# A change to a kernel

A Trainium2 kernel in raw Bass. Each change is traced through the code before it is run; then its result is given, and at the end why.

## The inputs

From the reference program:

~~~python
kernel_name = 'mk_xattn_ffn_d2_seqx_r8_9327f2'
~~~

The reference program's inputs, by name, type and shape:

~~~text
x: float32 [128, 64, 128]
ctx_1024: float32 [128, 64, 128]
L0_xattn_Wq: float32 [128, 128]
L0_xattn_bq: float32 [128]
L0_xattn_Wo: float32 [128, 128]
L0_xattn_bo: float32 [128]
L0_ffn_centroids: float32 [64, 128]
L0_ffn_expert_biases: float32 [64]
L0_ffn_Ws_up: float32 [128, 64]
L0_ffn_Ws_down: float32 [64, 128]
L0_ffn_W_up: float32 [64, 128, 64]
L0_ffn_W_down: float32 [64, 64, 128]
L1_xattn_Wq: float32 [128, 128]
L1_xattn_bq: float32 [128]
L1_xattn_Wk: float32 [128, 128]
L1_xattn_bk: float32 [128]
L1_xattn_Wv: float32 [128, 128]
L1_xattn_bv: float32 [128]
L1_xattn_Wo: float32 [128, 128]
L1_xattn_bo: float32 [128]
L1_ffn_weight: float32 [128, 128]
L1_ffn_ln_gamma: float32 [128]
L1_ffn_ln_beta: float32 [128]
~~~

## The kernel

This version passes the check below. Parts that the changes do not touch are left out, as marked.

~~~python
from contextlib import ExitStack
import numpy as np
import concourse.bass as bass
from concourse import mybir
F32 = mybir.dt.float32
F32R = mybir.dt.float32r
BF16 = mybir.dt.bfloat16
F16 = mybir.dt.float16
I32 = mybir.dt.int32
ALU = mybir.AluOpType
ACT = mybir.ActivationFunctionType
AX = mybir.AxisListType
P = 128
S = 64
# ... lines 15 to 18 left out
E = 64
FH = 64
PAIRS = E // 2 + 1
# ... lines 22 to 26 left out
def at_least(eng, sem, value):
    if isinstance(value, int) and value <= 0:
        return
    eng.wait_ge(sem, value)
def wait_apart(eng, sem, value, idle):
    at_least(eng, sem, value)
    if not isinstance(value, int):
        eng.sem_inc(idle, 1)
# ... lines 35 to 43 left out
def live(t, lag, count):
    return not isinstance(t, int) or 0 <= t - lag < count
def in_order(stages, count):
    def step(t, r):
        for stage, lag in stages:
            if live(t, lag, count):
                stage(t - lag, (r - lag) % 4)
    return step
def setup(nc, cst, dram, sem):
# ... lines 53 to 56 left out
    with ExitStack() as mem:
# ... lines 58 to 82 left out
        with nc.Block() as block:
# ... lines 84 to 87 left out
            def _(sp):
                with nc.allow_non_contiguous_dma("biases by column, 128 words each"):
                    for dst, src in loads:
                        sp.dma_start(dst, src).then_inc(landed, 16)
                    sp.wait_ge(zeroed, 1)
                    for dst, src in spectral_loads:
                        sp.dma_start(dst, src).then_inc(landed, 16)
            @block.vector
            def _(dve):
# ... lines 97 to 103 left out
                nc.vector.tensor_copy(bqB[:], cst["bqc"][:].to_broadcast([P, P])).then_inc(made, 1)
                dve.wait_ge(bias, 1)
                nc.vector.tensor_copy(cst["centT"][:], pbias[:, P:P + E]).then_inc(done, 1)
# ... lines 107 to 112 left out
                nc.vector.tensor_scalar(cst["beta"][:], pbias[:, 256:257], 1.0 / (D * D), None, ALU.mult).then_inc(w_chain, 1)
# ... lines 114 to 118 left out
                nc.vector.tensor_scalar(cst["wt"][:], wt_raw[:], wabs[:], 1.5 * 2 ** 23, ALU.mult, ALU.add).then_inc(w_chain, 1)
                dve.wait_ge(w_chain, 5)
                nc.vector.tensor_scalar(cst["wt"][:], cst["wt"][:], 1.5 * 2 ** 23, 1.0, ALU.subtract, ALU.min).then_inc(w_chain, 1)
# ... lines 122 to 128 left out
                nc.tensor.transpose(pbias[:, P:P + E], cent[:], cst["ident"][0:E, 0:E])
# ... lines 130 to 132 left out
                    ins = nc.tensor.transpose(pw[:, k, :], w1[:, k, :], cst["ident"][:])
# ... lines 134 to 137 left out
def attention(nc, cst, dram, x, ctxT, x_res, sem, n_tiles=TILES):
# ... lines 139 to 141 left out
    with ExitStack() as mem:
        def sb(name, shape, dt=F32):
            return mem.enter_context(nc.sbuf_tensor(name, shape, dt))
        def psum(name, shape, dt=F32):
            return mem.enter_context(nc.psum_tensor(name, shape, dt))
# ... lines 147 to 197 left out
        idle = {e: sem(f"a_idle_{e}") for e in ("dve", "sp", "pool")}
        def expand(eng, ops, t, r, b):
            at_least(eng, split_out, t + 1)
            at_least(eng, scored, t - 1)
            ops.tensor_tensor(kx[:, r % 2, b], kT[:, r % 2, b, :].unsqueeze(1).to_broadcast([P, 8, S]),
                              cst["hmask"][:].unsqueeze(2).to_broadcast([P, 8, S]), ALU.mult).then_inc(keys[b], 1)
        with nc.Block() as block:
            @block.sync
            def _(sp):
                def step(t, r):
                    if not live(t, 0, n_tiles):
                        return
                    wait_apart(sp, projected, t - 3, idle["sp"])
                    wait_apart(sp, stats, 2 * (t - 3), idle["sp"])
                    sp.dma_start(x_res[:, bass.ds(t, 1), :], x[bass.ds(t, 1)].rearrange("a p d -> p a d")).then_inc(loaded[r], 16)
                    sp.dma_start(xcT[:, r, 1, :], ctxT[:, bass.ds(t * P, P)]).then_inc(loaded[r], 16)
                    if isinstance(t, int) and t in weight_loads:
                        at_least(sp, raw_padded, 1)
                        for dst, src in weight_loads[t]:
                            sp.dma_start(dst, src).then_inc(raw_landed, 16)
                weight_loads = {
                    5: [(raw[:, 0, 0:E // 2 * P].rearrange("p (e f) -> p e f", f=FH), dram["W_up"].rearrange("e d f -> d e f"))],
                    8: [(raw[64 * k:64 * k + 64, 1, 0:E // 2 * P].rearrange("f (j d) -> f j d", d=D),
                         dram["W_down"].rearrange("(j k) f d -> k f j d", k=2)[k]) for k in range(2)],
                    9: [(raw[:, 0, E // 2 * P:E // 2 * P + FH], dram["Ws_up"]), (raw[0:FH, 1, E // 2 * P:], dram["Ws_down"])],
                }
                pipeline(sp, n_tiles, peeled, 4, step)
                sp.wait_ge(raw_landed, 16 * 5)
            @block.vector
            def _(dve):
                def stats_of(t, r):
                    at_least(dve, loaded[r], t // 4 * 32 + 32 if isinstance(t, int) else (t - r) * 8 + 32)
                    wait_apart(dve, rstd_done, 2 * (t - 1), idle["dve"])
                    nc.vector.bn_stats(st[:, r % 2, :], x_res[:, bass.ds(t, 1), :]).then_inc(stats, 1)
                def aggregate(t, r):
                    wait_apart(dve, stats, 2 * t + 1, idle["dve"])
                    nc.vector.bn_aggr(mv[:, r % 2, :], st[:, r % 2, :]).then_inc(stats, 1)
                def norm(t, r):
                    at_least(dve, rstd_done, 2 * t + 2)
                    at_least(dve, turned, t - 1)
                    nc.vector.tensor_scalar(xn[:, r % 2, :], x_res[:, bass.ds(t, 1), :], mv[:, r % 2, 0:1],
                                            rstd[:, r % 2, :], ALU.subtract, ALU.mult).then_inc(normed, 1)
# ... lines 240 to 242 left out
                def shift(t, r):
                    at_least(dve, maxed, t + 1)
                    at_least(dve, p_turned, t - 1)
                    nc.vector.tensor_tensor(prob[:, r % 2], ps[:], mx[:, r % 2, :].unsqueeze(2).to_broadcast([P, H, S]),
                                            ALU.subtract).then_inc(shifted, 1)
# ... lines 248 to 252 left out
                def scale_out(t, r):
                    at_least(dve, recip, t + 1)
                    at_least(dve, o_turned, t - 1)
                    nc.vector.tensor_tensor(o[:, r % 2], po[:, :, 0:8], rden[:, r % 2, :].unsqueeze(2).to_broadcast([P, H, HD]),
                                            ALU.mult).then_inc(scaled, 1)
# ... lines 258 to 266 left out
            def _(pool):
                nc.gpsimd.memset(raw[:, :, E // 2 * P:], 0.0).then_inc(raw_padded, 1)
# ... lines 269 to 273 left out
                def low_part(t, k):
                    cols = bass.ds((t // 4 - peeled // 4) * piece, piece)
                    wait_apart(pool, high, t // 2 + k + 1, idle["pool"])
                    nc.gpsimd.tensor_tensor(cst[("wul", "wdl")[k]][:, cols], raw[:, k, cols],
                                            cst[("wuh", "wdh")[k]][:, cols].bitcast(F32), ALU.subtract)
                def step(t, r):
                    if live(t, 2, n_tiles):
                        expand(pool, nc.gpsimd, t - 2, (r - 2) % 4, 1)
                    if live(t, 0, n_tiles):
                        at_least(pool, stats, 2 * t + 2)
                        wait_apart(pool, normed, t - 1, idle["pool"])
                        nc.gpsimd.tensor_scalar(ve[:, r % 2, :], mv[:, r % 2, 1:2], 1e-5, None, ALU.add).then_inc(rstd_done, 1)
                        at_least(pool, rstd_done, 2 * t + 1)
                        nc.gpsimd.tensor_tensor(rstd[:, r % 2, :], ve[:, r % 2, :], cst["mhalf"][:], ALU.pow).then_inc(rstd_done, 1)
                    if live(t, 1, n_tiles):
                        at_least(pool, normed, t)
                        nc.gpsimd.tensor_tensor(x_res[:, bass.ds(t - 1, 1), :], x_res[:, bass.ds(t - 1, 1), :],
                                                cst["boe"][:].unsqueeze(1), ALU.add).then_inc(biased, 1)
                    if not isinstance(t, int) and r % 2 == 1:
                        low_part(t - r, r // 2)
                pipeline(pool, n_tiles, peeled, 4, step)
            @block.scalar
            def _(act):
                act.wait_ge(preset, 3)
                def probs_out(t, r):
                    at_least(act, p_turned, t + 1)
                    at_least(act, weighed, t - 1)
                    nc.scalar.copy(pT[:, r % 2], ppT[:]).then_inc(p_out, 1)
                def turned_copy(t, r):
                    at_least(act, turned, t + 1)
                    at_least(act, projected, t - 3)
                    nc.scalar.copy(xcT[:, r % 4, 0, :], pt_in[:, 0, :]).then_inc(turned_out, 1)
                def o_copy(t, r):
                    at_least(act, o_turned, t + 1)
                    at_least(act, wo_done, t - 1)
                    nc.scalar.copy(oT[:, r % 2], pb[:, 0, :]).then_inc(o_out, 1)
                def split(t, r):
# ... lines 311 to 318 left out
                    for b in range(2):
                        for d in range(2):
                            ins = nc.scalar.copy(vx[64 * d:64 * d + 64, r % 4, :, b, d, 0:8],
# ... lines 322 to 327 left out
                def high_part(t, k):
                    if isinstance(t, int) or k % 2:
# ... lines 330 to 333 left out
                    nc.scalar.copy(cst[("wuh", "wdh")[k // 2]][:, cols], raw[:, k // 2, cols]).then_inc(high, 1)
                order = ((exponent, 4), (turned_copy, 1), (o_copy, 6), (probs_out, 4), (split, 1), (high_part, 0))
                pipeline(act, n_tiles, peeled, 4, in_order(order, n_tiles))
            @block.tensor
            def _(pe):
# ... lines 339 to 353 left out
                def turn_probs(t, r):
                    at_least(pe, exped, t + 1)
                    at_least(pe, p_out, t)
                    for j in range(8):
                        ins = nc.tensor.transpose(ppT[:, j, :], prob[:, r % 2, 2 * j:2 * j + 2].rearrange("p a k -> p (a k)"),
                                                  cst["ident"][:])
                    ins.then_inc(p_turned, 1)
                def turn_in(t, r):
                    at_least(pe, normed, t + 1)
                    at_least(pe, turned_out, t)
                    nc.tensor.transpose(pt_in[:, 0, :], xn[:, r % 2, :], cst["ident"][:]).then_inc(turned, 1)
                def turn_o(t, r):
                    at_least(pe, scaled, t + 1)
                    at_least(pe, added, t)
                    nc.tensor.transpose(pb[:, 0, :], o[:, r % 2].rearrange("p h d -> p (h d)"), cst["ident"][:]).then_inc(o_turned, 1)
                def project(t, r):
                    at_least(pe, turned_out, t + 1)
                    at_least(pe, loaded[r % 4], (t // 4) * 32 + 32 if isinstance(t, int) else (t - r % 4) * 8 + 32)
# ... lines 372 to 385 left out
                order = ((scores, 3), (turn_in, 1), (weigh, 5), (turn_o, 6), (turn_probs, 4), (project, 1), (out_project, 6))
                pipeline(pe, n_tiles, peeled, 4, in_order(order, n_tiles))
def experts(nc, cst, dram, x_res, y_mean, y_rstd, sem, chunks=TILES // 4):
    turns = chunks * PAIRS
    with ExitStack() as mem:
        def sb(name, shape, dt=F32):
            return mem.enter_context(nc.sbuf_tensor(name, shape, dt))
        def psum(name, shape, dt=F32):
            return mem.enter_context(nc.psum_tensor(name, shape, dt))
        sel = sb("e_sel", [P, (PAIRS - 1) * P], F16)
# ... lines 396 to 412 left out
        aff = sb("r_aff", [P, 4, E])
        th = sb("r_th", [P, 4, E])
        biased = sb("r_biased", [P, 4, E])
        m8 = sb("r_m8", [P, 4, TOP])
        rep = sb("r_rep", [P, 4, E])
        chosen = sb("r_chosen", [P, 4, E])
        uv = sb("r_uv", [P, 2, 4, E])
        den = sb("r_den", [P, 4, E])
        gate = sb("r_gate", [P, 4, E])
        w_all = sb("r_w_all", [P, 4, E])
        w_top = sb("r_w_top", [P, 4, E])
        wsum = sb("r_wsum", [P, 4])
# ... lines 425 to 438 stand in the diff
        gate_done = sem("e_gate")
        silued = sem("e_silu")
        gated = sem("e_gated")
        m_high = sem("e_m_high")
        m_low = sem("e_m_low")
        down_done = sem("e_down")
        y_out = sem("e_y_out")
        y_turned = sem("e_y_turned")
        y_added = sem("e_y_added")
# ... lines 448 to 454 stand in the diff
        normed = sem("r_normed")
        turned = sem("r_turned")
        turned_out = sem("r_turned_out")
        affine = sem("r_affine")
        aff_out = sem("r_aff_out")
        biased_done = sem("r_biased_done")
        top = sem("r_top")
        marked = sem("r_marked")
        compared = sem("r_compared")
        powers = sem("r_powers")
        summed = sem("r_summed")
        inverted = sem("r_inverted")
        weighed = sem("r_weighed")
        added_up = sem("r_added_up")
        normaliser = sem("r_normaliser")
# ... lines 470 to 475 stand in the diff
                step(n, n, lambda lag, n=n: (n - lag) // PAIRS)
            with eng.Fori(1, turns // unroll) as g:
                for r in range(unroll):
                    step(g * unroll + r, r, lambda lag, g=g, r=r: g * 2 + (r - lag) // PAIRS)
            for n in range(turns, turns + 9):
                step(n, n % unroll, lambda lag, n=n: (n - lag) // PAIRS)
        padded = sem("e_padded")
        with nc.Block() as block:
            @block.gpsimd
            def _(pool):
                nc.gpsimd.memset(x_res[:, TILES:TILES + 4, :], 0.0).then_inc(padded, 1)
                pool.wait_ge(padded, 1)
                def after(semaphore, value):
                    wait_apart(pool, semaphore, value, idle["pool"])
                def y_root(c):
                    after(y_stats, 2 * c - 2)
                    nc.gpsimd.tensor_scalar(y_ve[:], y_mv[:, :, 1:2], 1e-5, None, ALU.add).then_inc(y_eps, 1)
                    nc.gpsimd.tensor_tensor(y_mean[:, bass.ds((c - 2) * 4, 4)], y_mv[:, :, 0], cst["ones"][:, 0:4],
                                            ALU.mult).then_inc(y_rooted, 1)
                    after(y_eps, c - 1)
                    nc.gpsimd.tensor_tensor(y_rstd[:, bass.ds((c - 2) * 4, 4)], y_ve[:, :, 0], cst["mhalf"][:].to_broadcast([P, 4]),
                                            ALU.pow).then_inc(y_rooted, 1)
                def route(c):
                    after(stats, 2 * c + 2)
                    nc.gpsimd.tensor_scalar(ve[:], mv[:, :, 1], 1e-5, None, ALU.add).then_inc(rstd_done, 1)
                    after(rstd_done, 2 * c + 1)
                    nc.gpsimd.tensor_tensor(rstd[:], ve[:], cst["mhalf"][:].to_broadcast([P, 4]), ALU.pow).then_inc(rstd_done, 1)
                    nc.gpsimd.tensor_tensor(xc[:], x_res[:, bass.ds(c * 4, 4), :], mv[:, :, 0:1].to_broadcast([P, 4, D]),
                                            ALU.subtract).then_inc(centred, 1)
                    after(rstd_done, 2 * c + 2)
                    after(centred, c + 1)
                    nc.gpsimd.tensor_tensor(xn[:], xc[:], rstd[:].unsqueeze(2).to_broadcast([P, 4, D]), ALU.mult).then_inc(normed, 1)
                    if not isinstance(c, int) or c >= 2:
                        y_root(c)
                    after(aff_out, c + 1)
                    nc.gpsimd.tensor_tensor(biased[:], aff[:], cst["eb"][:].unsqueeze(1).to_broadcast([P, 4, E]), ALU.add).then_inc(biased_done, 1)
                    nc.gpsimd.tensor_scalar(uv[:, 0], th[:], 1.0, None, ALU.add)
                    nc.gpsimd.tensor_scalar(uv[:, 1], th[:], -1.0, 1.0, ALU.mult, ALU.add).then_inc(powers, 1)
                    for k in range(2):
                        after(powers, 3 * c + 1 + k)
                        nc.gpsimd.tensor_tensor(uv[:], uv[:], uv[:], ALU.mult).then_inc(powers, 1)
                    after(powers, 3 * c + 3)
                    nc.gpsimd.tensor_tensor(den[:], uv[:, 0], uv[:, 1], ALU.add).then_inc(summed, 1)
                    after(inverted, c + 1)
                    nc.gpsimd.tensor_tensor(w_all[:], uv[:, 0], gate[:], ALU.mult).then_inc(weighed, 1)
                    after(compared, c + 1)
                    after(weighed, 2 * c + 1)
# ... lines 523 to 532 stand in the diff
                    route(c)
                y_root(chunks + 1)
# ... lines 535 to 540 stand in the diff
                    for j in range(4):
                        ins = nc.vector.bn_stats(st[:, j, :], x_res[:, bass.ds(c * 4 + j, 1), :])
                    ins.then_inc(stats, 1)
                def aggregate(c, b):
                    wait_apart(dve, stats, 2 * c + 1, idle["dve"])
                    for j in range(4):
                        ins = nc.vector.bn_aggr(mv[:, j, :], st[:, j, :])
                    ins.then_inc(stats, 1)
                def y_stats_of(c, b):
                    if isinstance(c, int) and c < 2:
                        return
                    wait_apart(dve, y_added, c - 1, idle["dve"])
                    wait_apart(dve, y_rooted, 2 * (c - 2), idle["dve"])
# ... lines 554 to 556 left out
                def y_aggregate(c, b):
                    if isinstance(c, int) and c < 2:
                        return
                    wait_apart(dve, y_stats, 2 * c - 3, idle["dve"])
# ... lines 561 to 563 left out
                def low_part(c, b):
                    at_least(dve, turned_out, c + 1)
                    nc.vector.tensor_tensor(xl[:, b, :], xs[:].rearrange("p j t -> p (j t)"), xh[:, b, :].bitcast(F32),
                                            ALU.subtract).then_inc(x_low, 1)
                def top_of(c, b):
                    wait_apart(dve, biased_done, c + 1, idle["dve"])
# ... lines 570 to 572 left out
                def mark(tiles):
                    def do(c, b):
                        wait_apart(dve, top, c + 1, idle["dve"])
# ... lines 576 to 584 left out
                def invert(tile):
                    def do(c, b):
                        wait_apart(dve, summed, c + 1, idle["dve"])
                        ins = nc.vector.reciprocal(gate[:, tile, :], den[:, tile, :])
                        if tile == 3:
                            ins.then_inc(inverted, 1)
                    return do
                def add_up(c, b):
                    wait_apart(dve, weighed, 2 * c + 2, idle["dve"])
                    nc.vector.tensor_reduce(wsum[:], w_top[:], AX.X, ALU.add).then_inc(added_up, 1)
                def add_eps(c, b):
                    wait_apart(dve, added_up, 2 * c + 1, idle["dve"])
                    nc.vector.tensor_scalar(wsum_e[:], wsum[:], 1e-8, None, ALU.add).then_inc(added_up, 1)
# ... lines 598 to 606 stand in the diff
                        for route_step in route.values():
                            route_step(0, 0)
                    if live(n, 0, turns):
# ... lines 610 to 618 stand in the diff
                    if live(n, 1, turns):
                        at_least(dve, m_high, n)
                        at_least(dve, down_done, n - 3)
                        nc.vector.tensor_tensor(ml[:, (r - 1) % 3, :], m[:, (r - 1) % 3, :], mh[:, (r - 1) % 3, :].bitcast(F32),
                                                ALU.subtract).then_inc(m_low, 1)
                    if live(n, 0, turns) and r % PAIRS in route:
                        route[r % PAIRS](chunk(0) + 1, (r // PAIRS + 1) % 2)
                    if live(n, 8, turns) and (r - 8) % PAIRS == PAIRS - 1:
                        c = chunk(8)
                        at_least(dve, y_turned, c + 1)
                        nc.vector.tensor_tensor(x_res[:, bass.ds(c * 4, 4), :], x_res[:, bass.ds(c * 4, 4), :], pt[:],
                                                ALU.add).then_inc(y_added, 1)
                drive(dve, step)
                y_stats_of(chunks + 1, 0)
                y_aggregate(chunks + 1, 0)
            @block.scalar
            def _(act):
                def turned_copy(c, b):
                    at_least(act, turned, c + 1)
                    nc.scalar.copy(xs[:], pt[:])
                def high_part(c, b):
                    at_least(act, up_done, (c - 1) * PAIRS)
                    nc.scalar.copy(xh[:, b, :], pt[:].rearrange("p j t -> p (j t)")).then_inc(turned_out, 1)
                def affinities(c, b):
                    at_least(act, affine, c + 1)
                    nc.scalar.copy(aff[:], pt_aff)
# ... lines 645 to 652 stand in the diff
                            route_step(0, 0)
                    if live(n, 0, turns):
                        at_least(act, up_done, n + 1)
                        at_least(act, gated, n - 2)
                        nc.scalar.activation(s[:, r % 3, :], pu[r % 3][:], ACT.Silu).then_inc(silued, 1)
                    if live(n, 1, turns):
                        at_least(act, gated, n)
                        at_least(act, down_done, n - 3)
                        nc.scalar.copy(mh[:, (r - 1) % 3, :], m[:, (r - 1) % 3, :]).then_inc(m_high, 1)
                    if live(n, 0, turns) and r % PAIRS in route:
                        route[r % PAIRS](chunk(0) + 1, (r // PAIRS + 1) % 2)
                    if live(n, 4, turns) and (r - 4) % PAIRS == PAIRS - 1:
                        c = chunk(4)
                        at_least(act, down_done, (c + 1) * PAIRS)
                        at_least(act, y_turned, c)
                        nc.scalar.copy(yT[:], py[((r - 4) // PAIRS) % 2][:]).then_inc(y_out, 1)
                drive(act, step)
            @block.tensor
            def _(pe):
                pe.wait_ge(landed, 16)
                def turn_in(c, b):
                    at_least(pe, normed, c + 1)
                    at_least(pe, y_added, c - 1)
                    for j in range(4):
                        ins = nc.tensor.transpose(pt[:, j, :], xn[:, j, :], cst["ident"][:])
                    ins.then_inc(turned, 1)
                def affinities(c, b):
                    at_least(pe, turned_out, c + 1)
                    for j in range(4):
# ... lines 682 to 693 stand in the diff
                            route_step(0, 0)
                    pair = r % PAIRS
                    w = slice(pair * P, pair * P + P)
                    if live(n, 0, turns):
                        b = (r // PAIRS) % 2
                        at_least(pe, x_low, chunk(0) + 1)
                        at_least(pe, silued, n - 2)
# ... lines 701 to 710 stand in the diff
                        w = slice(pd * P, pd * P + P)
                        k = (r - 3) % 3
                        out = py[((r - 3) // PAIRS) % 2][:]
                        at_least(pe, m_low, n - 2)
                        if pd == 0:
                            at_least(pe, y_out, chunk(3) - 1)
                        nc.tensor.matmul(out, cst["wdh"][:, w], mh[:, k, :], start=(pd == 0), stop=False)
                        nc.tensor.matmul(out, cst["wdl"][:, w], mh[:, k, :], start=False, stop=False)
                        nc.tensor.matmul(out, cst["wdh"][:, w], ml[:, k, :], start=False, stop=(pd == PAIRS - 1)).then_inc(down_done, 1)
                    if live(n, 6, turns) and (r - 6) % PAIRS == PAIRS - 1:
                        c = chunk(6)
                        at_least(pe, y_out, c + 1)
                        at_least(pe, g_out, c + 2)
                        for j in range(4):
                            ins = nc.tensor.transpose(pt[:, j, :], yT[:, j * P:(j + 1) * P], cst["ident"][:])
                        ins.then_inc(y_turned, 1)
                    if live(n, 0, turns) and r % PAIRS in route:
                        route[r % PAIRS](chunk(0) + 1, (r // PAIRS + 1) % 2)
                drive(pe, step)
# ... lines 730 to 736 left out
    both = lambda m: np.kron(np.eye(2), m)
# ... lines 738 to 742 left out
def spectrum(nc, cst, ctx, x_res, y_mean, y_rstd, vf, sums, sem, n_tiles=TILES):
    with ExitStack() as mem:
        def sb(name, shape, dt=F32):
            return mem.enter_context(nc.sbuf_tensor(name, shape, dt))
        def psum(name, shape, dt=F32):
            return mem.enter_context(nc.psum_tensor(name, shape, dt))
# ... lines 749 to 763 left out
        idle = {e: sem(f"c_idle_{e}") for e in ("dve", "sp", "pool")}
        with nc.Block() as block:
            @block.sync
            def _(sp):
                def load(t, k):
                    wait_apart(sp, transformed, t - 3, idle["sp"])
                    sp.dma_start(cin[:, k:k + 1, :], ctx[bass.ds(t, 1)].rearrange("a p d -> p a d")).then_inc(loaded[k], 16)
                pipeline(sp, n_tiles, 8, 4, in_order(((load, 0),), n_tiles))
            @block.vector
            def _(dve):
                def norm(t, k):
                    at_least(dve, transformed, t - 1)
                    nc.vector.tensor_scalar(xn[:, k % 2, :], x_res[:, bass.ds(t, 1), :], y_mean[:, bass.ds(t, 1)],
                                            y_rstd[:, bass.ds(t, 1)], ALU.subtract, ALU.mult).then_inc(normed, 1)
# ... lines 778 to 783 left out
                def head_sum(t, k):
                    wait_apart(dve, products, t + 1, idle["dve"])
# ... lines 786 to 790 left out
            def _(pool):
                def multiply(t, k):
                    at_least(pool, q_out, t + 1)
                    at_least(pool, summed, t - 1)
                    nc.gpsimd.tensor_tensor(pp[:, k % 2], qf[:, k % 2, 0, :].unsqueeze(1).to_broadcast([P, 2, D]), qf[:, k % 2, 1:3, :],
                                            ALU.mult).then_inc(products, 1)
                def residual_bias(t, k):
                    wait_apart(pool, normed, t + 1, idle["pool"])
                    nc.gpsimd.tensor_tensor(x_res[:, bass.ds(t, 1), :], x_res[:, bass.ds(t, 1), :], cst["bo1"][:].unsqueeze(1), ALU.add)
                pipeline(pool, n_tiles, 12, 4, in_order(((multiply, 4), (residual_bias, 3)), n_tiles))
            @block.scalar
            def _(act):
                def spectra_out(t, k):
                    at_least(act, transformed, t + 1)
                    at_least(act, projected, t - 1)
                    nc.scalar.copy(xf[:, k % 2], pf[k % 2][:, 0:3, :]).then_inc(f_out, 1)
                pipeline(act, n_tiles, 12, 4, in_order(((spectra_out, 2),), n_tiles))
            @block.tensor
            def _(pe):
                def transform(t, k):
                    at_least(pe, normed, t + 1)
                    at_least(pe, loaded[k], (t // 4) * 16 + 16 if isinstance(t, int) else (t - k) * 4 + 16)
# ... lines 813 to 822 left out
def delays(nc, cst, sums, cf, sem):
    G = TILES // 8
    with ExitStack() as mem:
        def sb(name, shape, dt=F32):
            return mem.enter_context(nc.sbuf_tensor(name, shape, dt))
# ... lines 828 to 845 left out
        with nc.Block() as block:
            @block.tensor
            def _(pe):
# ... lines 849 to 854 left out
                for g in range(G):
                    ins = nc.tensor.transpose(pc[:, g, :], w[:, 2 * g:2 * g + 2, :].rearrange("p b d -> p (b d)"), cst["ident"][:])
# ... lines 857 to 864 left out
            def _(dve):
# ... lines 866 to 873 left out
                nc.vector.tensor_tensor(e[:], ext[:, :, 0:S], m8[:, :, TOP - DELAYS:TOP - DELAYS + 1].to_broadcast([P, 2 * G, S]),
                                        ALU.subtract).then_inc(shifted, 1)
# ... lines 876 to 883 left out
                nc.vector.tensor_tensor(w[:], w[:], e[:], ALU.mult).then_inc(chain, 1)
# ... lines 885 to 889 left out
                nc.vector.tensor_tensor(w[:], w[:], wsum[:].unsqueeze(2).to_broadcast([P, 2 * G, S]), ALU.mult).then_inc(weights, 1)
            @block.scalar
            def _(act):
# ... lines 893 to 895 left out
                nc.scalar.copy(cT[:], pc[:]).then_inc(w_out, 1)
                for k, src in enumerate((pa, pb)):
                    act.wait_ge(transformed, k + 1)
                    nc.scalar.copy(cf[:, k].rearrange("p t h -> p (t h)"), src[:].rearrange("p g c -> p (g c)"))
def mix(nc, cst, x_res, vf, cf, xnT, amax, sem):
    W = 2
    groups = TILES // W
    with ExitStack() as mem:
        def sb(name, shape, dt=F32):
            return mem.enter_context(nc.sbuf_tensor(name, shape, dt))
# ... lines 906 to 913 left out
        py = [mem.enter_context(nc.psum_tensor(f"m_py{i}", [P, 4, P], F32)) for i in range(2)]
        pt = [mem.enter_context(nc.psum_tensor(f"m_pt{i}", [P, 4, P], F32)) for i in range(2)]
# ... lines 916 to 925 left out
        idle = {e: sem(f"m_idle_{e}") for e in ("dve", "act", "pool")}
        with nc.Block() as block:
            def product(eng, g, k, j):
                return eng.tensor_tensor(
                    rr[:, k % 2, j].rearrange("p t (h d) -> p (t h) d", d=HD),
                    vf[:, bass.ds(g * W, W), :].rearrange("p t (h d) -> p (t h) d", d=HD),
                    cf[:, j, bass.ds(g * W, W), :].rearrange("p t h -> p (t h)").unsqueeze(2).to_broadcast([P, W * H, HD]), ALU.mult)
            @block.gpsimd
            def _(pool):
                def multiply(g, k):
                    wait_apart(pool, inverted, g - 1, idle["pool"])
                    product(nc.gpsimd, g, k, 0).then_inc(products[0], 1)
                def inverse_root(g, k):
                    wait_apart(pool, stats, 2 * g + 2, idle["pool"])
                    wait_apart(pool, normed, g - 1, idle["pool"])
# ... lines 941 to 946 left out
            def _(dve):
# ... lines 948 to 950 left out
                def stats_of(g, k):
                    wait_apart(dve, added, g + 1, idle["dve"])
                    wait_apart(dve, rstd_done, 2 * (g - 1), idle["dve"])
# ... lines 954 to 956 left out
                def aggregate(g, k):
                    wait_apart(dve, stats, 2 * g + 1, idle["dve"])
# ... lines 959 to 968 left out
                def largest(g, k):
                    wait_apart(dve, t_out, g + 1, idle["dve"])
# ... lines 971 to 975 left out
            def _(act):
                def o_copy(g, k):
                    at_least(act, inverted, g + 1)
                    at_least(act, projected, g - 1)
                    nc.scalar.copy(oT[:, k % 2], po[k % 2][:, 0:W, :]).then_inc(o_out, 1)
                def affine(g, k):
                    wait_apart(act, turned, g + 1, idle["act"])
                    nc.scalar.activation(xnT[:, bass.ds(g * W * P, W * P)], pt[k % 2][:, 0:W, :], ACT.Identity,
                                         bias=cst["ln_beta"][:], scale=cst["ln_gamma"][:]).then_inc(t_out, 1)
                def sum_out(g, k):
                    wait_apart(act, projected, g + 1, idle["act"])
                    nc.scalar.copy(x_res[:, bass.ds(g * W, W), :], py[k % 2][:, 0:W, :]).then_inc(added, 1)
# ... lines 988 to 1004 left out
                        ins = nc.tensor.matmul(py[k % 2][:, j, :], cst["ident"][:], x_res[:, bass.ds(g * W + j, 1), :],
                                               start=False, stop=True)
# ... lines 1007 to 1011 left out
                        ins = nc.tensor.transpose(pt[k % 2][:, j, :], xn[:, k % 2, j, :], cst["ident"][:])
                    ins.then_inc(turned, 1)
                pipeline(pe, groups, 10, 2, in_order(((project, 3), (invert, 1), (turn, 6)), groups))
def ternary(nc, cst, x_res, xnT, amax, out, sem, chunks=TILES // 4):
    with ExitStack() as mem:
        def sb(name, shape, dt=F32):
            return mem.enter_context(nc.sbuf_tensor(name, shape, dt))
# ... lines 1019 to 1023 left out
        pg = mem.enter_context(nc.psum_tensor("t_pg", [P, 512], F32))
        py = [mem.enter_context(nc.psum_tensor(f"t_py{i}", [P, 4, P], F32)) for i in range(2)]
# ... lines 1026 to 1030 left out
        stored = [sem(f"t_stored{i}") for i in range(4)]
        idle = {e: sem(f"t_idle_{e}") for e in ("dve", "sp")}
        with nc.Block() as block:
            @block.vector
            def _(dve):
                nc.vector.tensor_reduce(gcol[:], amax[:], AX.X, ALU.max).then_inc(chain, 1)
                dve.wait_ge(across, 1)
                nc.vector.tensor_reduce(grow[:], pg[0:1, 0:P], AX.X, ALU.max).then_inc(chain, 1)
# ... lines 1039 to 1041 left out
                nc.vector.tensor_scalar(bound[:, 1:2], pg[:, P:P + 1], -edge, None, ALU.mult).then_inc(chain, 1)
# ... lines 1043 to 1047 left out
                def sum_up(c, k):
                    at_least(dve, multiplied, c + 1)
                    at_least(dve, stored[k], c // 4 * 16 if isinstance(c, int) else (c - k) * 4)
                    nc.vector.scalar_tensor_tensor(res[:, k].rearrange("p j d -> p (j d)"), py[k % 2][:].rearrange("p j d -> p (j d)"),
                                                   cst["beta"][:], x_res[:, bass.ds(c * 4, 4), :].rearrange("p j d -> p (j d)"),
                                                   ALU.mult, ALU.add).then_inc(summed, 1)
                pipeline(dve, chunks, 5, 4, in_order(((clip, 0), (sum_up, 1)), chunks))
            @block.tensor
            def _(pe):
                pe.wait_ge(chain, 1)
                nc.tensor.transpose(pg[0:1, 0:P], gcol[:], cst["ident"][:]).then_inc(across, 1)
                pe.wait_ge(chain, 2)
                nc.tensor.matmul(pg[:, P:P + 1], cst["ones"][0:1, :], grow[:], start=True, stop=True).then_inc(across, 1)
# ... lines 1061 to 1068 left out
            def _(sp):
                def store(c, k):
                    wait_apart(sp, summed, c + 1, idle["sp"])
                    sp.dma_start(out[bass.ds(c * 4, 4)].rearrange("j p d -> p j d"), res[:, k]).then_inc(stored[k], 16)
                pipeline(sp, chunks, 5, 4, in_order(((store, 1),), chunks))
                for q in stored:
                    sp.wait_ge(q, 16 * (chunks // 4))
# ... lines 1076 to 1086 left out
def two_layers(nc, d, out):
    with ExitStack() as mem:
        def sb(name, shape, dt=F32):
            return mem.enter_context(nc.sbuf_tensor(name, shape, dt))
        def sem(name):
            return mem.enter_context(nc.semaphore(name))
# ... lines 1093 to 1101 left out
        cst = {name: sb(name, shape, dt) for name, (shape, dt) in shapes.items()}
# ... lines 1103 to 1122 left out
        ternary(nc, cst, x_res, xnT2, amax, out.rearrange(tile, p=2), sem)
# ... lines 1124 to 1150 left out
~~~

## The check

Each version is built for the chip and then run in the instruction-level simulator with its race detector on. The run must end, and the outputs must be finite and agree with the reference within bounds. A version can fail by a data race, a semaphore race, a deadlock, NaN or inf, wrong values, a read of memory that it has not written, or a refusal by the build. The simulator fills memory that was never written with NaN and refuses most reads of bytes that still belong to an earlier tile.

## Change 1, to the kernel above

~~~diff
--- before.py
+++ after.py
@@ -425,14 +425,15 @@
         wsum_e = sb("r_wsum_e", [P, 4])
         wrec = sb("r_wrec", [P, 4])
         cw = sb("r_cw", [P, 4, E])
-        cwp = sb("r_cwp", [P, 4, 2, E], F16)
+        cwF = sb("r_cwF", [E, 4, P])
         cwT = sb("r_cwT", [P, 2, 512], F16)
+        gt = sb("e_gt", [P, 2, 512])
         pu = [psum(f"e_pu{i}", [P, 512]) for i in range(3)]
         pg = [psum(f"e_pg{i}", [P, 512]) for i in range(2)]
         py = [psum(f"e_py{i}", [P, 512]) for i in range(2)]
         pt = psum("e_pt", [P, 4, P])
         pt_aff = pt[:, 0:2, :].rearrange("p a (b e) -> p (a b) e", e=E)
-        pt_gates = pt[:, 0:2, :].rearrange("p a b -> p (a b)").bitcast(F16).rearrange("p (t e) -> p t e", t=4)
+        scratch = nc.dram_tensor("gates_scratch", (2, E, 512), F32, kind="Internal").ap()
         landed = sem("e_landed")
         x_low = sem("e_x_low")
         up_done = sem("e_up")
@@ -448,7 +449,7 @@
         y_stats = sem("e_y_stats")
         y_eps = sem("e_y_eps")
         y_rooted = sem("e_y_rooted")
-        idle = {e: sem(f"e_idle_{e}") for e in ("dve", "act", "pool")}
+        idle = {e: sem(f"e_idle_{e}") for e in ("dve", "act", "pool", "sp", "pe")}
         stats = sem("r_stats")
         rstd_done = sem("r_rstd")
         centred = sem("r_centred")
@@ -470,6 +471,11 @@
         gates = sem("r_gates")
         g_turned = sem("r_g_turned")
         g_out = sem("r_g_out")
+        g_low = sem("r_g_low")
+        stored = sem("e_stored")
+        spread = [sem(f"e_spread{k}") for k in range(2)]
+        by_dma = tuple(range(3, 30, 2))
+        by_pe = tuple(p for p in range(PAIRS - 1) if p not in by_dma)
         def drive(eng, step):
             unroll = 2 * PAIRS
             for n in range(unroll):
@@ -523,10 +529,6 @@
                     nc.gpsimd.tensor_tensor(w_top[:], w_all[:], chosen[:], ALU.mult).then_inc(weighed, 1)
                     after(normaliser, c + 1)
                     nc.gpsimd.tensor_tensor(cw[:], w_top[:], wrec[:].unsqueeze(2).to_broadcast([P, 4, E]), ALU.mult).then_inc(gates, 1)
-                    after(gates, 3 * c + 1)
-                    nc.gpsimd.tensor_copy(cwp[:, :, 0, :], cw[:]).then_inc(gates, 1)
-                    after(gates, 3 * c + 2)
-                    nc.gpsimd.tensor_tensor(cwp[:, :, 1, :], cw[:], cwp[:, :, 0, :], ALU.subtract).then_inc(gates, 1)
                 for c in range(2):
                     route(c)
                 with pool.Fori(2, chunks + 1) as c:
@@ -535,6 +537,27 @@
             @block.sync
             def _(sp):
                 sp.dma_start(sel[:], dram["sel"]).then_inc(landed, 16)
+                def store(c, b):
+                    wait_apart(sp, gated, (c - 1) * PAIRS, idle["sp"])
+                    wait_apart(sp, g_out, c + 1, idle["sp"])
+                    sp.dma_start(scratch[b], cwF[:].rearrange("e j t -> e (j t)")).then_inc(stored, 16)
+                def step(n, r, chunk):
+                    if isinstance(n, int) and n == 0:
+                        store(0, 0)
+                    if live(n, 0, turns) and r % PAIRS in by_dma:
+                        pair = r % PAIRS
+                        i = by_dma.index(pair)
+                        if i == 0:
+                            wait_apart(sp, stored, 16 * (chunk(0) + 1), idle["sp"])
+                        before = by_dma[i - 2] - (PAIRS if i < 2 else 0)
+                        wait_apart(sp, gated, n - (pair - before) + 1, idle["sp"])
+                        for e in range(2):
+                            sp.dma_start(gt[64 * e:64 * e + 64, i % 2, :],
+                                         scratch[(r // PAIRS) % 2, 2 * pair + e].unsqueeze(0).to_broadcast([FH, 512])).then_inc(spread[i % 2], 16)
+                    if live(n, 0, turns) and r % PAIRS == PAIRS - 2:
+                        store(chunk(0) + 1, (r // PAIRS + 1) % 2)
+                drive(sp, step)
+                sp.wait_ge(stored, 16 * (chunks + 1))
             @block.vector
             def _(dve):
                 def stats_of(c, b):
@@ -598,9 +621,12 @@
                 def normalise(c, b):
                     wait_apart(dve, added_up, 2 * c + 2, idle["dve"])
                     nc.vector.reciprocal(wrec[:], wsum_e[:]).then_inc(normaliser, 1)
+                def gates_low(c, b):
+                    at_least(dve, g_out, c + 1)
+                    nc.vector.tensor_tensor(cwT[E:P, b, :], cwF[:].rearrange("e j t -> e (j t)"), cwT[0:E, b, :], ALU.subtract).then_inc(g_low, 1)
                 route = {1: stats_of, 2: aggregate, 9: y_stats_of, 10: y_aggregate, 13: low_part, 16: top_of, 17: mark((0, 1)),
                          18: mark((2, 3)), 19: compare, 20: invert(0), 21: invert(1), 22: invert(2), 23: invert(3), 25: add_up,
-                         26: add_eps, 27: normalise}
+                         26: add_eps, 27: normalise, 31: gates_low}
                 def step(n, r, chunk):
                     if isinstance(n, int) and n == 0:
                         dve.wait_ge(padded, 1)
@@ -610,9 +636,14 @@
                         pair = r % PAIRS
                         at_least(dve, silued, n + 1)
                         at_least(dve, m_low, n - 2)
-                        if pair < PAIRS - 1:
-                            at_least(dve, gate_done, chunk(0) * (PAIRS - 1) + pair + 1)
-                            ins = nc.vector.tensor_tensor(m[:, r % 3, :], s[:, r % 3, :], pg[r % 2][:], ALU.mult)
+                        if pair in by_pe:
+                            i = by_pe.index(pair)
+                            at_least(dve, gate_done, chunk(0) * len(by_pe) + i + 1)
+                            ins = nc.vector.tensor_tensor(m[:, r % 3, :], s[:, r % 3, :], pg[i % 2][:], ALU.mult)
+                        elif pair in by_dma:
+                            i = by_dma.index(pair)
+                            at_least(dve, spread[i % 2], chunk(0) * (16 * len(by_dma)) + 32 * (i // 2 + 1))
+                            ins = nc.vector.tensor_tensor(m[:, r % 3, :], s[:, r % 3, :], gt[:, i % 2, :], ALU.mult)
                         else:
                             ins = nc.vector.tensor_scalar(m[:, r % 3, :], s[:, r % 3, :], 1.0, None, ALU.mult)
                         ins.then_inc(gated, 1)
@@ -645,8 +676,10 @@
                     nc.scalar.activation(th[:], pt_aff, ACT.Tanh, scale=0.125).then_inc(aff_out, 1)
                 def gates_copy(c, b):
                     at_least(act, g_turned, c + 1)
-                    nc.scalar.copy(cwT[:, b, :], pt_gates.rearrange("p t e -> p (t e)")).then_inc(g_out, 1)
-                route = {10: turned_copy, 11: high_part, 13: affinities, 31: gates_copy}
+                    at_least(act, stored, 16 * c)
+                    nc.scalar.copy(cwF[:], pt[0:E])
+                    nc.scalar.copy(cwT[0:E, b, :], pt[0:E].rearrange("e j t -> e (j t)")).then_inc(g_out, 1)
+                route = {10: turned_copy, 11: high_part, 13: affinities, 29: gates_copy}
                 def step(n, r, chunk):
                     if isinstance(n, int) and n == 0:
                         for route_step in route.values():
@@ -682,12 +715,12 @@
                         ins = nc.tensor.matmul(pt_aff[:, j, :], xs[:, j, :], cst["centT"][:], start=True, stop=True)
                     ins.then_inc(affine, 1)
                 def turn_gates(c, b):
-                    at_least(pe, gates, 3 * c + 3)
-                    at_least(pe, aff_out, c + 1)
+                    wait_apart(pe, gates, c + 1, idle["pe"])
+                    wait_apart(pe, aff_out, c + 1, idle["pe"])
                     for j in range(4):
-                        ins = nc.tensor.transpose(pt_gates[:, j, :], cwp[:, j].rearrange("p a e -> p (a e)"), cst["ident16"][:])
+                        ins = nc.tensor.transpose(pt[0:E, j, :], cw[:, j, :], cst["ident"][:])
                     ins.then_inc(g_turned, 1)
-                route = {9: turn_in, 12: affinities, 31: turn_gates}
+                route = {9: turn_in, 12: affinities, 29: turn_gates}
                 def step(n, r, chunk):
                     if isinstance(n, int) and n == 0:
                         for route_step in route.values():
@@ -701,10 +734,10 @@
                         nc.tensor.matmul(pu[r % 3][:], cst["wuh"][:, w], xh[:, b, :], start=True, stop=False)
                         nc.tensor.matmul(pu[r % 3][:], cst["wul"][:, w], xh[:, b, :], start=False, stop=False)
                         nc.tensor.matmul(pu[r % 3][:], cst["wuh"][:, w], xl[:, b, :], start=False, stop=True).then_inc(up_done, 1)
-                        if pair < PAIRS - 1:
+                        if pair in by_pe:
                             at_least(pe, gated, n - 1)
-                            at_least(pe, g_out, chunk(0) + 1)
-                            nc.tensor.matmul(pg[r % 2][:], sel[:, w], cwT[:, b, :],
+                            at_least(pe, g_low, chunk(0) + 1)
+                            nc.tensor.matmul(pg[by_pe.index(pair) % 2][:], sel[:, w], cwT[:, b, :],
                                              start=True, stop=True).then_inc(gate_done, 1)
                     if live(n, 3, turns):
                         pd = (r - 3) % PAIRS
~~~

### Trace

1. The hunks in order.
 - Allocations: `cwp` goes; `cwF` [64,4,128] F32, `gt` [128,2,512] F32 and DRAM `scratch` (2,64,512) F32 come. `pt_gates` goes.
 - `idle` gains "sp" and "pe".
 - New semaphores `g_low`, `stored`, `spread[0..1]`; tuples `by_dma` and `by_pe`.
 - Pool: two copies into `cwp` and their `gates` increments go.
 - SP: `store`, broadcast loads into `gt`, a final wait.
 - DVE: `gates_low` at pair 31; the gating multiply picks `pg`, `gt` or 1.0.
 - ACT: `gates_copy` writes `cwF` and `cwT[0:E]`, moved from 31 to 29.
 - PE: `turn_gates` transposes `cw` in F32, moved to 29; the gate matmul runs only for `by_pe`, on bank index % 2, after `g_low`.

2. Shapes and operands. `pt[0:E, j, :]` is [64,128]; `cw[:, j, :]` is [128,64] with a 128x128 identity, all F32. Four of these fill 2048 bytes, one bank. PSUM stays at 3+2+2+1 = 8 banks. `gates_low` reads `cwF` and `cwT[0:E, b]`, both starting at partition 0, and writes partitions 64..127. The Trainium skill's page on VectorE warns of two SBUF inputs that start in different quadrants; here both start in quadrant 0. The row layout is as before: old `cwp` put high at 0..63 and low at 64..127 ("p a e -> p (a e)"), so `sel` still fits. Closed.

3. Space: `gt` 4096 + `cwF` 2048 - `cwp` 1024 = +5120 bytes per partition. Most allocations are left out, so no total can be formed.

4. Tuples. `by_dma` = 3,5,...,29, 14 entries. `by_pe` = 0,1,2,4,...,28,30,31, 18 entries. Gate counts: DVE waits for `chunk(0) * 18 + i + 1`, and PE increments once per such pair, in the same order. Chunk 0 pair 4: i = 3, value 4. Chunk 2 pair 0: 37. Correct.

5. Is a `pg` bank rewritten while DVE reads it? PE waits for `gated >= n - 1`, so turns up to n-2 are done. Pair 2 (i=2, bank 0) follows pair 0, which is n-2. Pair 4 (bank 1) follows pair 1. Pair 0 of the next chunk takes bank 0, last used by pair 30, n-3; pair 1 takes bank 1, last used by pair 31, n-3. With 18 even, the parity carries over. Closed by `at_least(pe, gated, n - 1)`.

6. `gt` slots. Pair 7 has i=2, before=3: SP waits for `gated >= n - 3`, with n=7 value 4, so turn 3 is gated. For i=0, before = 27-33 = -6, value n-8; at n=36 that is 28, turn 27 of chunk 0, whose i=12 is slot 0. For i=1, before = 29-33 = -4, again n-8; at n=38 value 30, turn 29, slot 1. At n=3 the value is -5 and `at_least` returns. Each slot's previous reader is finished.

7. `spread` values. Each pair adds 2 x 16 = 32; 7 pairs per slot per chunk give 224 = 16 * 14. DVE waits for `chunk*224 + 32*(i//2+1)`: pair 29, i=13, gives 224. Chunk 1 pair 3 gives 256. The skill's DMA page warns about two transfers in flight sharing one semaphore. The two halves of one pair do share one, but the wait asks for the sum of both, and the next pair on that slot is issued only after `gated`, hence after DVE saw the full count. No other mix of increments can meet the wait.

8. Scratch. `store(c, b)` writes half c%2 after `gated >= (c-1)*33`. For c=2, 33: all of chunk 0 is multiplied, so its loads landed. RAW: at i=0 SP waits for `stored >= 16*(chunk+1)`; in chunk 1 that is 32, meaning store(0) and store(1) are both complete. Store(2) comes only at pair 31. The skill states that DMAs on one queue are not ordered without a semaphore wait; this wait supplies it, and later loads are issued after it.

9. `cwF` reuse. `gates_copy(c)` overwrites it. SP's read: `at_least(act, stored, 16 * c)` covers store(c-1). That also keeps a single store in flight, since store(c) needs `g_out >= c+1`. DVE's read in `gates_low(c-1)`: does anything order it? ACT waits for `g_turned >= c+1`; PE issues `turn_gates(c)` at pair 29 of chunk c-1, after pair 0 of that chunk waited for `g_low >= c`. Closed by that wait.

10. First `cwF` copy has no increment; the second carries `g_out`. The skill calls ScalarE's queue strict FIFO, and the readers DVE and SP wait on the second copy's completion. The code writes `aff` and then increments on the Tanh in the same manner, which Pool relies on.

11. `cwT`. Half b is rewritten for c after chunk c-2's gate matmuls: these precede `turn_gates(c)` on PE, whose matmuls complete in order by the skill's TensorE page. The low half is written after `g_out`, hence after the same point. Gate matmuls read both halves after `g_low >= chunk+1`, which implies `g_out`.

12. `pt` is now wholly rewritten by `turn_gates`. `aff_out >= c+1` covers the affinity reads. The next `pt` writer, the y transposes at pair 5, keeps `g_out >= c+2`. For c=1 in chunk 0, `turn_in` at pair 9 comes after pair 0's `g_low >= 1`, implying `g_out >= 1`. The y addition at pair 7 precedes `turn_in` through `y_added`.

13. Removed Pool waits. Could Pool overwrite `cw` or `w_top` early? `cw(c)` follows `aff_out >= c+1`, hence PE `affinities(c)`, which is behind `turn_gates(c-1)`. That one waited for `gates >= c`, so the previous `cw` multiply had also finished reading `w_top` and `wrec`. The one `gates` increment per chunk matches `c + 1`; no printed wait keeps the factor 3.

14. Cycles? Startup: PE runs turn_in, affinities, turn_gates; ACT its four; DVE ends normalise, gates_low; SP waits for `g_out >= 1`. Linear. Steady: PE blocks at pair 29 for Pool, which needs DVE `normalise` at 27. DVE at 27 needs ACT step 27, `m_high` 27 and the `gt` load of pair 27, which needs turn 23 gated. All are behind the block. ACT at 29 before the copy needs `gated` 29 (DVE step 28), pair 28's matmul already issued, and `down_done` n-3 = 26, already reached since PE does its lag-3 work before the route. DVE at 31 needs `g_out`, which depends on nothing from DVE beyond 28 except `stored` of the previous store, long issued. PE at the next pair 0 waits for `g_low`; DVE step 31 needs `silued` of 31 and `down_done` 28, given by PE step 31 or earlier. No cycle.

15. Last trips. Stores run c = 0..chunks, and SP ends on `16 * (chunks + 1)`. Pool runs `route` to c = chunks, so `gates`, `g_turned` and `g_out` reach chunks+1. Tail turns have `live(n, 0, turns)` false on SP.

16. DRAM tensor name: `gates_scratch` is not scoped. A second call of `experts` would repeat it, but the caller's lines are left out. The single `W_up`/`W_down` set and the different later stages suggest one call.

17. Values: `gt` holds F32 gates, at least as exact as high plus low F16. `gt[64e:]` gets row 2*pair+e, which matches two experts of FH=64 per pair; the exact layout of `sel` is not printed, but `W_up` loads (e f) in that order.

18. No fault was found. The riskiest access is the overwrite of `cwF` by ACT while SP and DVE read it, closed by `at_least(act, stored, 16 * c)` and the chain through `at_least(pe, g_low, chunk(0) + 1)`. Remaining doubt is space, the unprinted caller and builder checks on the broadcast DMA. The forecast is a pass.

Verdict before the run: it passes the check (chance of passing: 84 in 100).

### Result

The version passed the check.

## Why change 1 passed

A near version failed with a data race:

~~~text
RaceCondition: Serialization hazard (Pool instruction with Q7 core 0 writing SBUF partitions 64-79 then Pool instruction with Q7 core 4 writing SBUF partitions 64-79): the earlier instruction is Pool instruction #574 and engine Pool is only synchronized with Pool instructions through #573 when the current instruction issues; two Q7 cores both reading, or both writing, the same 16 SBUF partitions at the same time can corrupt data and hang the Pool engine (seen on trn2 hardware). Make the Pool engine wait for the earlier instruction's completion before it issues the current one.
Earlier instruction:
[cut]
~~~

From that version to this one (the hunks that bear on the fault; 4 others are left out):

~~~diff
--- before.py
+++ after.py
@@ -530,12 +530,8 @@
                     after(normaliser, c + 1)
                     nc.gpsimd.tensor_tensor(cw[:], w_top[:], wrec[:].unsqueeze(2).to_broadcast([P, 4, E]), ALU.mult).then_inc(gates, 1)
-                    after(g_out, c + 1)
-                    nc.gpsimd.tensor_tensor(cwT[E:P, b, :], cwF[:].rearrange("e j t -> e (j t)"), cwT[0:E, b, :], ALU.subtract).then_inc(g_low, 1)
-                route(0, 0)
-                route(1, 1)
-                with pool.Fori(1, chunks // 2) as g:
-                    for b in range(2):
-                        route(2 * g + b, b)
-                route(chunks, 0)
+                for c in range(2):
+                    route(c)
+                with pool.Fori(2, chunks + 1) as c:
+                    route(c)
                 y_root(chunks + 1)
             @block.sync
@@ -626,7 +622,10 @@
                     wait_apart(dve, added_up, 2 * c + 2, idle["dve"])
                     nc.vector.reciprocal(wrec[:], wsum_e[:]).then_inc(normaliser, 1)
+                def gates_low(c, b):
+                    at_least(dve, g_out, c + 1)
+                    nc.vector.tensor_tensor(cwT[E:P, b, :], cwF[:].rearrange("e j t -> e (j t)"), cwT[0:E, b, :], ALU.subtract).then_inc(g_low, 1)
                 route = {1: stats_of, 2: aggregate, 9: y_stats_of, 10: y_aggregate, 13: low_part, 16: top_of, 17: mark((0, 1)),
                          18: mark((2, 3)), 19: compare, 20: invert(0), 21: invert(1), 22: invert(2), 23: invert(3), 25: add_up,
-                         26: add_eps, 27: normalise}
+                         26: add_eps, 27: normalise, 31: gates_low}
                 def step(n, r, chunk):
                     if isinstance(n, int) and n == 0:
~~~

The easiest place to break is the new subtract that fills `cwT[E:P, b, :]` from `cwF` and `cwT[0:E, b, :]`: its output starts at partition 64, its inputs at 0. Here it is `gates_low`, issued as `nc.vector.tensor_tensor(...)` after `at_least(dve, g_out, c + 1)`. It uses no Q7 core, and every printed Pool instruction in `experts` starts at partition 0.

The near version issued the same subtract as `nc.gpsimd.tensor_tensor(cwT[E:P, b, :], ...)`, last in `route`. Cores are counted from the operand's start partition, so there core 0 writes 64-79. In a 128-partition Pool instruction core 4 writes 64-79. The message gives this order, core 0 then core 4, with Pool synchronized only through #573 while the earlier instruction is #574. The source lines are cut from the message, but core 0 writes 64-79 only in an instruction whose output starts at partition 64, and among the printed Pool instructions only the subtract does; the later one is likely a full-height instruction after the last `route`, such as the write of `y_ve` in `y_root(chunks + 1)`, whose `after(y_stats, 2 * c - 2)` does not wait for `g_low`.

The deciding rule comes from the message: two cores both writing the same 16 partitions need a wait for the earlier instruction's completion. The Trainium skill's GPSIMD page adds that consecutive Pool instructions are no barrier between cores. On DVE the data order holds through `g_out` before the subtract and `g_low` before PE's gate matmul.

The trace in hindsight. The forecast was right. Steps 2, 9 and 11 decided it: the subtract's operands are legal on DVE, and `g_out` and `g_low` order its reads and its write. One sentence of step 12 is false but harmless: `turn_gates` does not rewrite `pt` wholly, since `pt[0:E, j, :]` covers all four column blocks on partitions 0 to 63 only; the waits that the step lists hold all the same. Step 1 also calls both removed Pool instructions copies, though the second is a subtract. The trace never asked what the same subtract would do on Pool, or whether any Pool instruction starts off partition 0; that is the risk the near version met, and step 18 named the `cwF` overwrite instead. Steps 16 and 17 rested on the unprinted caller and the contents of `sel`, and step 3 formed no total. The pass settles these for the build and the simulator: the space fits, the name does not clash, and the layout agrees. The chip was not run.

To carry over. When a change adds an elementwise instruction whose output starts at partition 64, check which engine issues it; on Pool, count the Q7 cores from each operand's start and look for a completion wait between it and neighbouring Pool instructions that start at partition 0.
